# A change to a kernel

A Trainium2 kernel in Tile. Each change is traced through the code before it is run; then its result is given, and at the end why.

## The kernel

This version passes the check below. Parts that the changes do not touch are left out, as marked.

~~~python
import math
from contextlib import ExitStack
import concourse.bass as bass
import concourse.tile as tile
from concourse import mybir
from concourse.masks import make_causal_mask, make_identity
from concourse._compat import with_exitstack
F32 = mybir.dt.float32
BF16 = mybir.dt.bfloat16
F32R = mybir.dt.float32r
AF = mybir.ActivationFunctionType
ALU = mybir.AluOpType
AX = mybir.AxisListType
PSUM = bass.MemoryType.PSUM
P = 128
GT = 4
EPS_LN = 1e-5
@with_exitstack
def two_layer_sandwich(
    ctx: ExitStack,
    tc: tile.TileContext,
    x,
# ... lines 23 to 38 left out
):
    nc = tc.nc
    B, T, D = x.shape
    NT = B * T // P
    NG = NT // GT
    TB = T // P
    DC = D // P
    GW = GT * P
    H0 = f0_w1.shape[1]
    HC = H0 // P
    FF = f1_wg.shape[1]
    NS = FF // (4 * P)
    xf = x.flatten_outer_dims().rearrange("(t p) d -> p t d", p=P)
    of = out.flatten_outer_dims().rearrange("(t p) d -> p t d", p=P)
    keep = ctx.enter_context(tc.tile_pool(name="keep", bufs=1))
    ps_stack = ExitStack()
    ps = ps_stack.enter_context(tc.tile_pool(name="ps", bufs=2, space=PSUM))
    def ps_a(name):
        return ps.tile([P, 1024], F32, tag="a", name=name)
    def ps_t(name):
        return ps.tile([P, 512], F32, tag="t", name=name)
    def ps_o(name):
        return ps.tile([P, 512], F32, tag="o", name=name, bufs=4)
    ident = keep.tile([P, P], F32, tag="ident", name="ident")
    make_identity(nc, ident)
    cmask = keep.tile([P, P], F32, tag="cmask", name="cmask")
    make_causal_mask(nc, cmask, mask_val=-3.0e38)
    ones = keep.tile([P, P], F32, tag="ones", name="ones")
    nc.gpsimd.memset(ones, 1.0)
    eps_t = keep.tile([P, 1], F32, tag="eps", name="eps_t")
    nc.gpsimd.memset(eps_t, EPS_LN)
    x_sb = keep.tile([P, NT, D], F32, tag="x", name="x_sb")
    aw_stack, l0_stack, p0_stack = ExitStack(), ExitStack(), ExitStack()
    p0 = p0_stack.enter_context(tc.tile_pool(name="p0", bufs=1, side="right"))
    w0 = l0_stack.enter_context(tc.tile_pool(name="w0", bufs=1))
    s0 = l0_stack.enter_context(tc.tile_pool(name="s0", bufs=2))
    wq0 = p0.tile([P, DC, D], F32, tag="wq0", name="wq0")
    nc.scalar.dma_start(out=wq0, in_=a0_wq.rearrange("(c p) f -> p c f", p=P))
    wkv0 = p0.tile([P, DC, P], F32, tag="wkv0", name="wkv0")
    nc.scalar.dma_start(out=wkv0, in_=a0_wkv.rearrange("(c p) f -> p c f", p=P))
    bq0 = p0.tile([P, D], F32, tag="bq0", name="bq0")
    nc.scalar.dma_start(out=bq0, in_=a0_bq.partition_broadcast(P))
    bkv0 = p0.tile([P, P], F32, tag="bkv0", name="bkv0")
    nc.scalar.dma_start(out=bkv0, in_=a0_bkv.partition_broadcast(P))
    w1 = w0.tile([P, DC, H0], F32R, tag="w1", name="w1")
    w2 = w0.tile([P, DC, H0], F32R, tag="w2", name="w2")
    w3 = w0.tile([P, HC, D], F32R, tag="w3", name="w3")
    def big(name, dtype):
        return s0.tile([P, DC * H0], dtype, tag="raw", name=name)
    def load_x(t0, t1):
        for t in range(t0, t1):
            nc.sync.dma_start(out=x_sb[:, t, :], in_=xf[:, t, :])
    def load_w(src, name):
        raw = big(f"raw_{name}", F32)
        s = src.rearrange("(c p) f -> p c f", p=P)
        n, f = s.shape[1:]
        for c in range(0, n, max(1, n // DC)):
            e = min(n, c + max(1, n // DC))
            nc.sync.dma_start(
                out=raw[:, c * f : e * f].rearrange("p (c f) -> p c f", f=f), in_=s[:, c:e, :]
            )
        return raw
# ... lines 101 to 105 left out
    def ln_stats(pool, srcs, name):
        n = len(srcs)
        st = pool.tile([P, n, 6], F32, tag=f"st{n}", name=f"st_{name}")
        mv = pool.tile([P, n, 2], F32, tag=f"mv{n}", name=f"mv_{name}", bufs=4)
        rs = pool.tile([P, n], F32, tag=f"rs{n}", name=f"rs_{name}", bufs=4)
        for k, s in enumerate(srcs):
            nc.vector.bn_stats(out=st[:, k, :], in_=s)
            nc.vector.bn_aggr(out=mv[:, k, :], in_=st[:, k, :])
        nc.scalar.activation(rs, mv[:, :, 1], AF.Sqrt, bias=eps_t)
        nc.vector.reciprocal(rs, rs)
        return mv, rs
    def ln_apply(dst, src, mv, rs, k):
        nc.vector.tensor_scalar(
            dst, src, mv[:, k, 0:1], rs[:, k : k + 1], ALU.subtract, ALU.mult
        )
    def transpose4(src, pt):
        for c in range(4):
            nc.tensor.transpose(pt[:, c * P : (c + 1) * P], src[:, c * P : (c + 1) * P], ident)
    def ln_group_T(pool, g, dst, name):
        tiles = [x_sb[:, GT * g + k, :] for k in range(GT)]
        mv, rs = ln_stats(pool, tiles, name)
        for k in range(GT):
            xn = pool.tile([P, D], F32, tag="xn", name=f"xn_{name}_{k}")
            ln_apply(xn, tiles[k], mv, rs, k)
            pt = ps_t(f"pt_{name}_{k}")
            transpose4(xn, pt)
            nc.scalar.copy(
                dst[:, :, k * P : (k + 1) * P], pt.rearrange("p (c t) -> p c t", c=DC)
            )
    def ln_residual(pool, src, t, name):
        mv, rs = ln_stats(pool, [src], name)
        tmp = pool.tile([P, D], F32, tag="tmp", name=f"tmp_{name}")
        ln_apply(tmp, src, mv, rs, 0)
        nc.gpsimd.tensor_tensor(x_sb[:, t, :], x_sb[:, t, :], tmp, ALU.add)
    NGRP, HPG, HD = 4, 8, 16
    NA = NGRP * HPG
    full = [P, NGRP, HPG, HD]
    ln0, qs, kvs = {}, {}, {}
    def l0_stats(g, ks=range(GT)):
        srcs = [x_sb[:, GT * g + k, :] for k in ks]
        mv, rs = ln_stats(s0, srcs, f"a0_{g}_{ks[0]}")
        for n, k in enumerate(ks):
            ln0[GT * g + k] = (mv, rs, n)
    def l0_project(t):
        xn = s0.tile([P, D], F32, tag="xn", name=f"xna_{t}")
        ln_apply(xn, x_sb[:, t, :], *ln0.pop(t))
        pt = ps_o(f"pt_a0_{t}") if t < 3 * GT else ps_a(f"pt_a0_{t}")[:, :D]
        transpose4(xn, pt)
        xT = s0.tile([P, DC, P], F32, tag="xT", name=f"xT_{t}")
# ... lines 155 to 165 left out
        q = s0.tile([P, D], F32, tag="q", name=f"q_{t}", bufs=7)
        kv = s0.tile([P, NGRP, 2, HD], F32, tag="kv", name=f"kv_{t}", bufs=8)
# ... lines 168 to 177 left out
    def l0_attn(g):
        ts = [GT * g + k for k in range(GT)]
        sc = s0.tile([P, GT * NA, 1], F32, tag="sc", name=f"sc_{g}", bufs=1)
# ... lines 181 to 185 left out
        mx = s0.tile([P, GT * NA], F32, tag="mx", name=f"mx_{g}", bufs=1)
        nc.vector.tensor_reduce(mx, sc, AX.X, ALU.max)
        at = s0.tile([P, GT * NA, 1], F32, tag="at", name=f"at_{g}", bufs=1)
        nc.vector.tensor_tensor(at, sc, mx.unsqueeze(2), ALU.subtract)
        nc.scalar.activation(at, at, AF.Exp, scale=1.0 / math.sqrt(HD))
        sm = s0.tile([P, GT * NA], F32, tag="sm", name=f"sm_{g}", bufs=1)
# ... lines 192 to 205 left out
        mv, rs = ln_stats(s0, aos, f"ao_{g}")
# ... lines 207 to 209 left out
    NQC = H0
    def junk_tile(name):
        return s0.tile([P, 2, GW], F32, tag="hl", name=name, bufs=4).rearrange("p s t -> p (s t)").bitcast(BF16)
    def quant_sums(raw, name):
        part = s0.tile([P, DC], F32, tag="part", name=f"part_{name}")
        for c in range(DC):
            nc.scalar.activation(
                junk_tile(f"abs_{name}_{c}")[:, :NQC], raw[:, c * NQC : (c + 1) * NQC], AF.Abs,
                accum_out=part[:, c : c + 1],
            )
        return part
    def quant_limits(part, name, pt):
        nc.tensor.matmul(pt[:, :DC], ones, part, start=True, stop=True)
        tot = s0.tile([P, 1], F32, tag="tot", name=f"tot_{name}")
        nc.vector.tensor_reduce(tot, pt[:, :DC], AX.X, ALU.add)
        th = s0.tile([P, 2], F32, tag="th", name=f"th_{name}", bufs=3)
        half = 0.5 / (P * DC * NQC)
        nc.vector.tensor_scalar(th[:, 0:1], tot, half, 0.5e-8, ALU.mult, ALU.add)
        nc.vector.tensor_scalar(th[:, 1:2], th[:, 0:1], -1.0, None, ALU.mult)
        return th
    def quant_apply(wt, raw, th, c):
        w = raw[:, c * NQC : (c + 1) * NQC]
        neg = junk_tile(f"neg_{c}")[:, :NQC]
        nc.vector.tensor_scalar(neg, w, th[:, 1:2], None, ALU.is_lt)
        nc.vector.scalar_tensor_tensor(
            wt.rearrange("p c f -> p (c f)")[:, c * NQC : (c + 1) * NQC],
            w, th[:, 0:1], neg, ALU.is_gt, ALU.subtract,
        )
    def l0_xT_stats(g):
        mv, rs = ln_stats(s0, [x_sb[:, GT * g + k, :] for k in range(GT)], f"f0_{g}")
        xT = big(f"xTg_{g}", F32R)[:, : 2 * DC * GW].rearrange("p (s c t) -> p s c t", s=2, c=DC)
        return xT, mv, rs
    def l0_xT(g, k, xs, pt):
        xT, mv, rs = xs
        xn = s0.tile([P, D], F32, tag="xn", name=f"xnf_{g}_{k}")
        ln_apply(xn, x_sb[:, GT * g + k, :], mv, rs, k)
        transpose4(xn, pt)
        src = pt.rearrange("p (c t) -> p c t", c=DC)
        cols = slice(k * P, (k + 1) * P)
        nc.scalar.copy(xT[:, 0, :, cols], src)
        nc.vector.tensor_tensor(
            xT[:, 1, :, cols], src, xT[:, 0, :, cols].bitcast(F32), ALU.subtract
        )
    def l0_hidden(g, hc, xT):
        cols = slice(hc * P, (hc + 1) * P)
        pa = ps_a(f"ph0_{g}_{hc}")
        for half, wt in ((0, w1), (1, w2)):
# ... lines 257 to 262 left out
        h = s0.tile([P, GW], F32, tag="h", name=f"h0_{g}_{hc}")
        nc.scalar.activation(h, pa[:, :GW], AF.Sigmoid)
        nc.vector.tensor_tensor(h, h, pa[:, GW:], ALU.mult)
        hl = s0.tile([P, 2, GW], F32R, tag="hl", name=f"hl0_{g}_{hc}", bufs=4)
# ... lines 267 to 270 left out
    def l0_out(g, hc, hl):
# ... lines 272 to 279 left out
        if hc == HC - 1:
            po = pos0.pop(g)
            mv, rs = ln_stats(s0, po, f"f0o_{g}")
            for k in range(GT):
                tmp = s0.tile([P, D], F32, tag="xn", name=f"tmp_{g}_{k}")
# ... lines 285 to 287 left out
    with tc.manual_schedule(engines={mybir.EngineType.PE}):
# ... lines 289 to 319 left out
        LAG = 3
        pend = []
        for g in range(NG):
            nxt = None
            for hc in range(HC):
                pend.append((g, hc, l0_hidden(g, hc, xs[0])))
                if g == 0:
# ... lines 327 to 332 left out
                    if hc == 6:
                        p0_stack.close()
                        aw = aw_stack.enter_context(tc.tile_pool(name="aw", bufs=1, side="right"))
                        wq1 = aw.tile([P, DC, D], F32, tag="wq1", name="wq1")
                        wkv1 = aw.tile([P, DC, 256], F32, tag="wkv1", name="wkv1")
                        nc.sync.dma_start(out=wq1, in_=a1_wq.rearrange("(c p) f -> p c f", p=P))
                        nc.sync.dma_start(out=wkv1, in_=a1_wkv.rearrange("(c p) f -> p c f", p=P))
                if len(pend) > LAG:
                    l0_out(*pend.pop(0))
                if g + 1 < NG:
                    if hc == 1 and g > 0:
                        l0_attn(g + 1)
                    if hc == 6:
                        nxt = l0_xT_stats(g + 1)
                    if hc in (8, 9):
                        pt = ps_a(f"pt_f{g + 1}_{hc}")
                        for u in range(2):
                            l0_xT(g + 1, 2 * (hc - 8) + u, nxt, pt[:, u * D : (u + 1) * D])
            xs = nxt
        while pend:
            l0_out(*pend.pop(0))
    l0_stack.close()
    ps_stack.close()
    at_stack = ExitStack()
    wc_pool = at_stack.enter_context(tc.tile_pool(name="wc", bufs=1))
    s1 = at_stack.enter_context(tc.tile_pool(name="s1", bufs=2))
    ps1 = at_stack.enter_context(tc.tile_pool(name="ps1", bufs=3, space=PSUM))
    wc1 = wc_pool.tile([P, DC, D], F32, tag="wc1", name="wc1")
    cos_t = wc_pool.tile([P, TB, 32], F32, tag="cos", name="cos_t")
    sin_t = wc_pool.tile([P, TB, 32], F32, tag="sin", name="sin_t")
# ... lines 363 to 365 left out
    NH, NKV, DK = 16, 4, 32
    REP = NH // NKV
    QS = 1.0 / math.sqrt(DK)
    QK = D + NKV * DK
    NQ = T // GW
    def ring(name, dtype=F32, shape=(P, 1024)):
        return ps1.tile(list(shape), dtype, tag="a", name=name)
    identb = wc_pool.tile([P, P], BF16, tag="identb", name="identb")
    nc.vector.tensor_copy(identb, ident)
    cmaskb = wc_pool.tile([P, P], BF16, tag="cmaskb", name="cmaskb")
    nc.vector.tensor_copy(cmaskb, cmask)
    onesb = wc_pool.tile([P, P], BF16, tag="onesb", name="onesb")
    nc.gpsimd.memset(onesb, 1.0)
    blockb = wc_pool.tile([P, REP, DK], BF16, tag="blockb", name="blockb")
    nc.gpsimd.memset(blockb, 0.0)
    for r in range(REP):
        nc.gpsimd.memset(blockb[DK * r : DK * r + DK, r, :], 1.0)
    pms = []
    for k in range(3):
        pm = wc_pool.tile([P, GT, REP, DK], BF16, tag=f"pm{k}", name=f"pm{k}")
        nc.gpsimd.memset(pm, 0.0)
        pms.append(pm)
    n_pm = 0
    def in_pieces(m, name):
        nonlocal n_pm
        pm = pms[n_pm % 3]
        n_pm += 1
        r1 = s1.tile([P, GT, REP], F32, tag="r1", name=f"r1_{name}")
        nc.gpsimd.tensor_copy(pm[:, :, :, 0], m)
        nc.gpsimd.tensor_tensor(r1, m, pm[:, :, :, 0], ALU.subtract)
        nc.gpsimd.tensor_copy(pm[:, :, :, 1], r1)
        nc.gpsimd.tensor_tensor(pm[:, :, :, 2], r1, pm[:, :, :, 1], ALU.subtract)
        return pm
    def pieces_T(pm, name):
        pt = ring(f"pmt_{name}", BF16, (P, GT, P))
        for ii in range(GT):
            nc.tensor.transpose(pt[:, ii, :], pm[:, ii, :, :].rearrange("p r f -> p (r f)"), identb)
        mT = s1.tile([P, GW], BF16, tag="mT", name=f"mT_{name}", bufs=3)
        nc.scalar.copy(mT, pt.rearrange("p i t -> p (i t)"))
        return mT
    def transposed(src, pt, n=4):
        for c in range(n):
            nc.tensor.transpose(pt[:, c * P : (c + 1) * P], src[:, c * P : (c + 1) * P], ident)
    class Batch:
        pass
    class Task:
        pass
    def a1_start(b):
        st = Batch()
        st.b = b
        st.q, st.k, st.v = {}, {}, {}
        st.ln = [
            ln_stats(s1, [x_sb[:, b * TB + h * GT + k, :] for k in range(GT)], f"a1_{b}_{h}")
            for h in range(TB // GT)
        ]
        st.oT = {}
        return st
    def project_parts(st, i):
        nm = f"{st.b}_{i}"
        h = Task()
        G, ig = divmod(i, GT)
        cols = slice(ig * P, (ig + 1) * P)
        def first():
            if ig == 0:
                st.q[G] = [
                    s1.tile([P, REP, GW], F32R, tag="q4", name=f"q4_{nm}_{g}", bufs=7)
                    for g in range(NKV)
                ]
                st.k[G] = s1.tile([P, NKV, GW], F32R, tag="k4", name=f"k4_{nm}", bufs=3)
                st.v[G] = s1.tile([P, GT, NKV * DK], F32, tag="v", name=f"v_{nm}", bufs=3)
            mv, rs = st.ln[G]
            xn = s1.tile([P, D], F32, tag="xn", name=f"xn1_{nm}")
            ln_apply(xn, x_sb[:, st.b * TB + i, :], mv, rs, ig)
            pt = ring(f"pxt_{nm}")
            transposed(xn, pt)
            h.xT = s1.tile([P, DC, P], F32, tag="xT", name=f"xT1_{nm}", bufs=1)
            nc.scalar.copy(h.xT.rearrange("p c t -> p (c t)"), pt[:, :D])
        def second():
            pa = ring(f"pqkv1_{nm}")
            for c in range(DC):
                nc.tensor.matmul(
                    pa[:, :D], h.xT[:, c, :], wq1[:, c, :], start=(c == 0), stop=(c == DC - 1)
                )
            for c in range(DC):
                nc.tensor.matmul(
                    pa[:, D : D + 256], h.xT[:, c, :], wkv1[:, c, :],
                    start=(c == 0), stop=(c == DC - 1),
                )
            nc.scalar.copy(st.v[G][:, ig, :], pa[:, QK : QK + NKV * DK])
            nhk = QK // DK
            src = pa[:, :QK].rearrange("p (h f) -> p h f", f=DK)
            ra = s1.tile([P, nhk, DK], F32, tag="ra", name=f"ra_{nm}", bufs=1)
            nc.vector.tensor_tensor(
                ra, src, cos_t[:, i, :].unsqueeze(1).to_broadcast([P, nhk, DK]), ALU.mult
            )
            rb = s1.tile([P, nhk, DK], F32, tag="rb", name=f"rb_{nm}", bufs=1)
            half = [P, nhk, DK // 2]
            for par in range(2):
                nc.vector.tensor_tensor(
                    rb[:, :, par::2], src[:, :, 1 - par :: 2],
                    sin_t[:, i, par::2].unsqueeze(1).to_broadcast(half), ALU.mult,
                )
            nc.gpsimd.tensor_tensor(ra, ra, rb, ALU.add)
            hk = s1.tile([P, NKV, 4, DK], F32R, tag="hl", name=f"hk_{nm}", bufs=3)
            kin = ra[:, NH:, :].unsqueeze(2).to_broadcast([P, NKV, 2, DK])
            nc.scalar.copy(hk[:, :, 0:2, :], kin)
            nc.gpsimd.tensor_tensor(hk[:, :, 2:4, :], kin, hk[:, :, 0:2, :].bitcast(F32), ALU.subtract)
            h.hk = hk.bitcast(F32).rearrange("p k s f -> p (k s f)")
            h.ra = ra
            h.hq = [q_halves(0)]
        def q_halves(g):
            hq = s1.tile([P, REP, 2, 2, DK], F32R, tag="hl", name=f"hq_{nm}_{g}", bufs=3)
            qin = h.ra[:, g * REP : (g + 1) * REP, :]
            for s in range(2):
                nc.scalar.copy(hq[:, :, s, 0, :], qin)
            for s in range(2):
                nc.gpsimd.tensor_tensor(
                    hq[:, :, s, 1, :], qin, hq[:, :, s, 0, :].bitcast(F32), ALU.subtract
                )
            return hq.bitcast(F32).rearrange("p k s t f -> p (k s t f)")
        def third():
            pt = ring(f"pk4_{nm}")
            transposed(h.hk, pt)
            transposed(h.hq[0], pt[:, D:])
            h.hq += [q_halves(1), q_halves(2)]
            nc.scalar.copy(st.k[G][:, :, cols], pt[:, :D].rearrange("p (c t) -> p c t", c=NKV))
            nc.vector.tensor_copy(
                st.q[G][0][:, :, cols], pt[:, D:].rearrange("p (c t) -> p c t", c=REP)
            )
        def fourth():
            pt = ring(f"pq4_{nm}")
            transposed(h.hq[1], pt)
            transposed(h.hq[2], pt[:, D:])
            h.hq.append(q_halves(3))
            for u in range(2):
                src = pt[:, u * D : (u + 1) * D].rearrange("p (c t) -> p c t", c=REP)
                eng = nc.scalar.copy if u else nc.vector.tensor_copy
                eng(st.q[G][1 + u][:, :, cols], src)
        def fifth():
            pt = ring(f"pq5_{nm}")
            transposed(h.hq[3], pt)
            nc.vector.tensor_copy(
                st.q[G][3][:, :, cols], pt[:, :D].rearrange("p (c t) -> p c t", c=REP)
            )
        return [first, second, third, fourth, fifth]
    def two(pa, c0, c1):
        return pa.rearrange("p (e k) -> p e k", e=2)[:, :, c0:c1]
    def score_step(tk, ii, ch):
        st, g, i = tk.st, tk.g, GT * tk.Q + ii
        k0 = ch * GW
        k1 = min(k0 + GW, (i + 1) * P)
        w = k1 - k0
        diag = k1 == (i + 1) * P
        for pr in range(2):
            pa = ring(f"psc_{tk.nm}_{ii}_{ch}_{pr}")
            for e in range(2):
                nc.tensor.matmul(
                    pa[:, e * GW : e * GW + w],
                    st.q[tk.Q][g][:, 2 * pr + e, ii * P : (ii + 1) * P],
                    st.k[ch][:, g, :w], start=True, stop=True,
                )
            if diag:
                for e in range(2):
                    nc.tensor.matmul(
                        pa[:, e * GW + w - P : e * GW + w], identb, cmaskb, start=False, stop=True,
                        skip_group_check=True,
                    )
            nc.vector.tensor_reduce(
                tk.mx[:, ii, 2 * pr : 2 * pr + 2, ch], two(pa, 0, w), AX.X, ALU.max, negate=True,
            )
    def maxima(tk):
        if tk.Q == 0:
            m = tk.mx[:, :, :, 0]
        else:
            m = s1.tile([P, GT, REP], F32, tag="mfin", name=f"mfin_{tk.nm}")
            nc.vector.tensor_reduce(m, tk.mx[:, :, :, : tk.Q + 1], AX.X, ALU.min)
        tk.pm = in_pieces(m, tk.nm)
    def maxima_T(tk):
        tk.mT = pieces_T(tk.pm, tk.nm)
    def prob_step(tk, j):
        st, g = tk.st, tk.g
        jj = j - GT * tk.Q
        c0 = max(jj, 0) * P
        pas = [ring(f"pst_{tk.nm}_{j}_{pr}") for pr in range(2)]
        for r in range(REP):
            e = (r % 2) * GW
            nc.tensor.matmul(
                pas[r // 2][:, e + c0 : e + GW],
                st.k[j // GT][:, g, (j % GT) * P : (j % GT + 1) * P],
                st.q[tk.Q][g][:, r, c0:], start=True, stop=False,
            )
        for r in range(REP):
            rows = slice(DK * r, DK * r + DK)
            e = (r % 2) * GW
            nc.tensor.matmul(
                pas[r // 2][:, e + c0 : e + GW], onesb[rows, :], tk.mT[rows, c0:],
                start=False, stop=True,
            )
        for pr in range(2):
            p = s1.tile([P, 2, GW], F32, tag="pT", name=f"pT_{tk.nm}_{j}_{pr}", bufs=6)
            nc.scalar.activation(p[:, :, c0:], two(pas[pr], c0, GW), AF.Exp, scale=QS)
            if jj >= 0:
                nc.gpsimd.affine_select(
                    out=p[:, :, c0 : c0 + P], in_=p[:, :, c0 : c0 + P],
                    compare_op=ALU.is_ge, fill=0.0, base=0,
                    pattern=[[0, 2], [1, P]], channel_multiplier=-1,
                )
            tk.pT[j, pr] = p
    def value_step(tk, j):
        st, g = tk.st, tk.g
        c0 = max(j - GT * tk.Q, 0) * P
        last = GT * tk.Q + GT - 1
        if j == 0:
            tk.po = ps1.tile([P, 1024], F32, tag="o", name=f"po_{tk.nm}", bufs=1)
        for half, lhs in (
            (0, st.v[j // GT][:, j % GT, g * DK : (g + 1) * DK]), (GW, ones[:, :DK])
        ):
            for r in range(REP):
                nc.tensor.matmul(
                    tk.po[DK * r : DK * r + DK, half + c0 : half + GW], lhs,
                    tk.pT[j, r // 2][:, r % 2, c0:], start=(j == 0), stop=(j == last),
                )
        del tk.pT[j, 0], tk.pT[j, 1]
        if j == last:
            tk.os = s1.tile([P, 2, GW], F32, tag="os", name=f"os_{tk.nm}", bufs=1)
            nc.scalar.copy(tk.os.rearrange("p s q -> p (s q)"), tk.po)
    def normalize_parts(tk):
        st = tk.st
        def first():
            pt = ring(f"psum_{tk.nm}")
            transposed(tk.os[:, 1, :], pt)
            rq = s1.tile([P, GT, REP], F32, tag="rq", name=f"rq_{tk.nm}")
            nc.vector.reciprocal(
                rq, pt[:, :GW].rearrange("p (i r f) -> p i r f", i=GT, r=REP)[:, :, :, 0]
            )
            tk.pr = in_pieces(rq, f"s{tk.nm}")
        def second():
            tk.rT = pieces_T(tk.pr, f"s{tk.nm}")
        def third():
            if tk.g == 0:
                st.oT[tk.Q] = s1.tile([P, NKV, GW], F32, tag="oT", name=f"oT_{tk.nm}", bufs=1)
            pb = ring(f"prb_{tk.nm}")
            nc.tensor.matmul(
                pb[:, :GW], blockb.rearrange("p r f -> p (r f)"), tk.rT, start=True, stop=True
            )
            nc.vector.tensor_tensor(st.oT[tk.Q][:, tk.g, :], tk.os[:, 0, :], pb[:, :GW], ALU.mult)
        return [first, second, third]
    def output_parts(st, Q):
        def part(i2):
            nm = f"{st.b}_{Q}_{i2}"
            py = ring(f"py_{nm}")
            for ii in (i2, i2 + 1):
                half = py[:, (ii - i2) * D : (ii - i2 + 1) * D]
                for c in range(DC):
                    nc.tensor.matmul(
                        half, st.oT[Q][:, c, ii * P : (ii + 1) * P], wc1[:, c, :],
                        start=(c == 0), stop=(c == DC - 1),
                    )
            ys = [py[:, k * D : (k + 1) * D] for k in range(2)]
            mv, rs = ln_stats(s1, ys, f"y_{nm}")
            for k in range(2):
                xt = x_sb[:, st.b * TB + GT * Q + i2 + k, :]
                tmp = s1.tile([P, D], F32, tag="xn", name=f"tmpy_{nm}_{k}")
                ln_apply(tmp, ys[k], mv, rs, k)
                nc.gpsimd.tensor_tensor(xt, xt, tmp, ALU.add)
        return [lambda: part(0), lambda: part(2)]
    tasks = []
    for b in range(B):
        for Q in range(NQ):
            for g in range(NKV):
                tk = Task()
                tk.b, tk.Q, tk.g, tk.n, tk.nm = b, Q, g, len(tasks), f"{b}_{Q}_{g}"
                tk.pT = {}
                tasks.append(tk)
    batches = {}
    def batch(b):
        if b not in batches:
            batches[b] = a1_start(b)
        return batches[b]
    due = {}
    def later(step, parts, apart=1):
        for k, f in enumerate(parts):
            due.setdefault(step + k * apart, []).append(f)
    w1a = None
    wg, wu = {}, {}
    wgv = f1_wg.rearrange("(c p) f -> p c f", p=P)
    wuv = f1_wu.rearrange("(c p) f -> p c f", p=P)
    def load_gate_up(pool, S):
        cols = slice(S * 4 * P, (S + 1) * 4 * P)
        for d, src, n in ((wg, wgv, "wg"), (wu, wuv, "wu")):
            d[S] = pool.tile([P, DC, 4 * P], F32, tag=f"{n}{S}", name=f"{n}{S}")
            nc.sync.dma_start(out=d[S], in_=src[:, :, cols])
    with tc.manual_schedule(engines={mybir.EngineType.PE}):
        for i in range(GT):
            for f in project_parts(batch(0), i):
                f()
        s_steps = [
            (tk, ii, ch)
            for tk in tasks for ii in range(GT) for ch in range(tk.Q + 1)
        ]
        t_steps = [(tk, j) for tk in tasks for j in range(GT * tk.Q + GT)]
        LEAD = 2
        pos = 0
        def scores_up_to(n):
            nonlocal pos
            while pos < min(n, len(s_steps)):
                tk, ii, ch = s_steps[pos]
                if ii == 0 and ch == 0:
                    tk.st = batch(tk.b)
                    tk.mx = s1.tile([P, GT, REP, NQ], F32, tag="mxs", name=f"mxs_{tk.nm}", bufs=3)
                score_step(tk, ii, ch)
                pos += 1
                if pos == len(s_steps) or s_steps[pos][0] is not tk:
                    maxima(tk)
        s_end, n = {}, 0
        for tk in tasks:
            n += GT * (tk.Q + 1)
            s_end[tk.n] = n
        scores_up_to(s_end[0])
        maxima_T(tasks[0])
        t0 = 0
        n_proj = GT
        for tk in tasks:
            quad = tk.n // NKV
            if tk.n % NKV in (1, 2) and quad + 1 < B * NQ:
                nb, nQ = divmod(quad + 1, NQ)
                for k in range(2):
                    i = GT * nQ + 2 * (tk.n % NKV - 1) + k
                    at = t0 + k * GT * (tk.Q + 1) // 2 - 2
                    due.setdefault(at, []).append(
                        lambda nb=nb, i=i, at=at: later(at + 1, project_parts(batch(nb), i))
                    )
            t0 += GT * (tk.Q + 1)
        prev = []
        def values(step):
            ptk, pj = prev.pop(0)
            value_step(ptk, pj)
            if pj == GT * ptk.Q + GT - 1:
                parts = normalize_parts(ptk)
                if ptk.g == NKV - 1:
                    parts = parts + output_parts(ptk.st, ptk.Q)
                later(step + 1, parts)
        for step, (tk, j) in enumerate(t_steps):
            for f in due.pop(step, []):
                f()
            nxt = tasks[tk.n + 1] if tk.n + 1 < len(tasks) else None
            if nxt is not None:
                left = GT * (tk.Q + 1) - 1 - j
                want = s_end[nxt.n] - max(0, (left - LEAD)) * (nxt.Q + 1) // (tk.Q + 1)
                before = pos
                scores_up_to(want)
                if before < s_end[nxt.n] <= pos:
                    later(step + 1, [lambda nxt=nxt: maxima_T(nxt)])
            if len(prev) > 1:
                values(step)
            prob_step(tk, j)
            prev.append((tk, j))
            if step == len(t_steps) - 3 * GT * NQ:
                aw_stack.close()
                w1a = ctx.enter_context(tc.tile_pool(name="w1a", bufs=1, side="right"))
                load_gate_up(w1a, 0)
        n = len(t_steps)
        while prev:
            values(n)
            n += 1
        while due:
            step = min(due)
            for f in due.pop(step):
                f()
    at_stack.close()
    ps = ctx.enter_context(tc.tile_pool(name="ps2", bufs=2, space=PSUM))
    def ps_o(name):
        return ps.tile([P, 512], F32, tag="o", name=name)
    w1b = ctx.enter_context(tc.tile_pool(name="w1b", bufs=1))
    s2 = ctx.enter_context(tc.tile_pool(name="s2", bufs=2))
    for S in range(1, NS):
        load_gate_up(w1b, S)
    wd = w1b.tile([P, NS * 4, D], F32, tag="wd", name="wd")
    wdv = f1_wd.rearrange("(f p) d -> p f d", p=P)
    for S in range(NS):
        nc.sync.dma_start(out=wd[:, 4 * S : 4 * S + 4, :], in_=wdv[:, 4 * S : 4 * S + 4, :])
    def f1_hidden(g, S, xT):
        nm = f"{g}_{S}"
        h = s2.tile([P, 4, GW], F32, tag=f"h{S}", name=f"h1_{nm}", bufs=1)
        ab = s2.tile([P, 4, GW], F32, tag="ab", name=f"ab_{nm}", bufs=1)
        for j in range(4):
            cols = slice(j * P, (j + 1) * P)
            pa = ps_a(f"ph1_{nm}_{j}")
            for half, wt in ((0, wg[S]), (1, wu[S])):
                for c in range(DC):
                    nc.tensor.matmul(
                        pa[:, half * GW : (half + 1) * GW], wt[:, c, cols], xT[:, c, :],
                        start=(c == 0), stop=(c == DC - 1),
                    )
            sg = s2.tile([P, GW], F32, tag="sg", name=f"sg1_{nm}_{j}")
            nc.scalar.activation(sg, pa[:, :GW], AF.Sigmoid)
            nc.vector.tensor_tensor(sg, sg, pa[:, :GW], ALU.mult)
            nc.vector.tensor_tensor(h[:, j, :], sg, pa[:, GW:], ALU.mult)
            nc.scalar.activation(ab[:, j, :], h[:, j, :], AF.Abs)
        g1 = s2.tile([P, 3, GW], BF16, tag="g1", name=f"g1_{nm}", bufs=1)
        g2 = s2.tile([P, 2, GW], BF16, tag="g2", name=f"g2_{nm}", bufs=1)
        g3 = s2.tile([P, GW], BF16, tag="g3", name=f"g3_{nm}", bufs=1)
        nc.vector.tensor_tensor(g1, ab[:, 0:3, :], ab[:, 1:4, :], ALU.is_ge)
        nc.vector.tensor_tensor(g2, ab[:, 0:2, :], ab[:, 2:4, :], ALU.is_ge)
        nc.vector.tensor_tensor(g3, ab[:, 0, :], ab[:, 3, :], ALU.is_ge)
        sa = s2.tile([P, 2, GW], BF16, tag="sa", name=f"sa_{nm}", bufs=1)
        sb = s2.tile([P, 2, GW], BF16, tag="sb", name=f"sb_{nm}", bufs=1)
        nc.vector.tensor_tensor(sa, g1[:, 0:2, :], g2, ALU.add)
        nc.vector.tensor_tensor(sb, g1[:, 1:3, :], g2, ALU.add)
        nc.vector.tensor_tensor(sa[:, 0, :], sa[:, 0, :], g3, ALU.add)
        nc.vector.tensor_tensor(sa[:, 1, :], sa[:, 1, :], g1[:, 0, :], ALU.subtract)
        nc.vector.tensor_tensor(sb[:, 0, :], g1[:, 2, :], sb[:, 0, :], ALU.subtract)
        nc.vector.tensor_tensor(sb[:, 1, :], sb[:, 1, :], g3, ALU.add)
        for j, (s, lim, op) in enumerate((
            (sa[:, 0, :], 2.0, ALU.is_ge), (sa[:, 1, :], 1.0, ALU.is_ge),
            (sb[:, 0, :], 0.0, ALU.is_ge), (sb[:, 1, :], 1.0, ALU.is_le),
        )):
            nc.vector.scalar_tensor_tensor(h[:, j, :], s, lim, h[:, j, :], op, ALU.mult)
        return h
    def f1_out(g, k, hs):
        t = GT * g + k
        po = ps_o(f"po1_{g}_{k}")
        for S in range(NS):
            for j in range(4):
                nc.tensor.matmul(
                    po, hs[S][:, j, k * P : (k + 1) * P], wd[:, 4 * S + j, :],
                    start=(S == 0 and j == 0), stop=(S == NS - 1 and j == 3),
                )
        ln_residual(s2, po, t, f"f1_{g}_{k}")
        nc.sync.dma_start(out=of[:, t, :], in_=x_sb[:, t, :])
    def f1_xT(g):
        xT = s2.tile([P, DC, GW], F32, tag="xTg", name=f"xTg1_{g}", bufs=1)
        ln_group_T(s2, g, xT, f"f1_{g}")
        return xT
    xT = f1_xT(0)
    for g in range(NG):
        hs = [f1_hidden(g, S, xT) for S in range(NS)]
        for k in range(GT):
            f1_out(g, k, hs)
            if k == 1 and g + 1 < NG:
                xT = f1_xT(g + 1)
def kernel(
    L0_attn_x, L0_attn_Wq, L0_attn_bq, L0_attn_Wkv, L0_attn_bkv, L0_ffn_w1, L0_ffn_w2,
    L0_ffn_w3, L1_attn_q_w, L1_attn_kv_w, L1_attn_c_w, L1_ffn_w_gate, L1_ffn_w_up,
    L1_ffn_w_down,
):
    import numpy as np
    import concourse.bacc as bacc
    from concourse.bass_utils import run_bass_kernel_spmd
    def lay(a):
        return np.ascontiguousarray(a)
    def hidden_columns(w):
        w = np.asarray(w)
        d, f = w.shape
        return lay(w.reshape(d, f // 512, 128, 4).transpose(0, 1, 3, 2).reshape(d, f))
    t_len, dk = np.shape(L0_attn_x)[1], 32
    pairs = np.arange(dk // 2, dtype=np.float32)
    freqs = np.float32(1.0) / np.float32(10000.0) ** (np.float32(2.0) * pairs / np.float32(dk))
    ang = np.arange(t_len, dtype=np.float32)[:, None] * freqs[None, :]
    cos, sin = np.cos(ang), np.sin(ang)
    ins = {
        "x": lay(L0_attn_x),
        "a0_wq": lay(L0_attn_Wq),
        "a0_bq": lay(L0_attn_bq),
        "a0_wkv": lay(L0_attn_Wkv),
        "a0_bkv": lay(L0_attn_bkv),
        "f0_w1": lay(np.asarray(L0_ffn_w1).T),
        "f0_w2": lay(np.asarray(L0_ffn_w2).T),
        "f0_w3": lay(np.asarray(L0_ffn_w3).T),
        "a1_wq": lay(np.asarray(L1_attn_q_w).T),
        "a1_wkv": lay(np.asarray(L1_attn_kv_w).T),
        "a1_wc": lay(np.asarray(L1_attn_c_w).T),
        "f1_wg": hidden_columns(L1_ffn_w_gate),
        "f1_wu": hidden_columns(L1_ffn_w_up),
        "f1_wd": lay(hidden_columns(np.asarray(L1_ffn_w_down).T).T),
        "rope_cos": lay(np.repeat(cos, 2, axis=1).astype(np.float32)),
        "rope_sin": lay(np.stack([-sin, sin], axis=-1).reshape(t_len, dk).astype(np.float32)),
    }
    nc = bacc.Bacc("TRN2", target_bir_lowering=False, num_devices=1)
    arrays, args = {}, []
    for name, a in ins.items():
        arrays[f"in_{name}"] = a
        args.append(
            nc.dram_tensor(f"in_{name}", a.shape, mybir.dt.from_np(a.dtype), kind="ExternalInput").ap()
        )
    shape = tuple(np.shape(L0_attn_x))
    args.append(nc.dram_tensor("out", shape, F32, kind="ExternalOutput").ap())
    with tile.TileContext(nc) as tc:
        two_layer_sandwich(tc, *args)
    r = run_bass_kernel_spmd(nc, [arrays], core_ids=[0])
    return r.results[0]["out"]
~~~

## The check

Each version is built for the chip and then run in the instruction-level simulator with its race detector on. The run must end, and the outputs must be finite and agree with the reference within bounds. A version can fail by a data race, a semaphore race, a deadlock, NaN or inf, wrong values, a read of memory that it has not written, or a refusal by the build. The simulator fills memory that was never written with NaN and refuses most reads of bytes that still belong to an earlier tile. Tile gives a tile its slot at its first write; tiles of one tag take their slots in the order in which the code first writes them, while other ready work may be reordered; a deadlock over slots is found when the kernel is built.

## Change 1, to the kernel above

~~~diff
--- before.py
+++ after.py
@@ -55,14 +55,10 @@
     ps = ps_stack.enter_context(tc.tile_pool(name="ps", bufs=2, space=PSUM))
     def ps_a(name):
         return ps.tile([P, 1024], F32, tag="a", name=name)
-    def ps_t(name):
-        return ps.tile([P, 512], F32, tag="t", name=name)
     def ps_o(name):
         return ps.tile([P, 512], F32, tag="o", name=name, bufs=4)
     ident = keep.tile([P, P], F32, tag="ident", name="ident")
     make_identity(nc, ident)
-    cmask = keep.tile([P, P], F32, tag="cmask", name="cmask")
-    make_causal_mask(nc, cmask, mask_val=-3.0e38)
     ones = keep.tile([P, P], F32, tag="ones", name="ones")
     nc.gpsimd.memset(ones, 1.0)
     eps_t = keep.tile([P, 1], F32, tag="eps", name="eps_t")
@@ -121,17 +117,6 @@
     def transpose4(src, pt):
         for c in range(4):
             nc.tensor.transpose(pt[:, c * P : (c + 1) * P], src[:, c * P : (c + 1) * P], ident)
-    def ln_group_T(pool, g, dst, name):
-        tiles = [x_sb[:, GT * g + k, :] for k in range(GT)]
-        mv, rs = ln_stats(pool, tiles, name)
-        for k in range(GT):
-            xn = pool.tile([P, D], F32, tag="xn", name=f"xn_{name}_{k}")
-            ln_apply(xn, tiles[k], mv, rs, k)
-            pt = ps_t(f"pt_{name}_{k}")
-            transpose4(xn, pt)
-            nc.scalar.copy(
-                dst[:, :, k * P : (k + 1) * P], pt.rearrange("p (c t) -> p c t", c=DC)
-            )
     def ln_residual(pool, src, t, name):
         mv, rs = ln_stats(pool, [src], name)
         tmp = pool.tile([P, D], F32, tag="tmp", name=f"tmp_{name}")
@@ -356,7 +341,7 @@
     at_stack = ExitStack()
     wc_pool = at_stack.enter_context(tc.tile_pool(name="wc", bufs=1))
     s1 = at_stack.enter_context(tc.tile_pool(name="s1", bufs=2))
-    ps1 = at_stack.enter_context(tc.tile_pool(name="ps1", bufs=3, space=PSUM))
+    ps1 = ctx.enter_context(tc.tile_pool(name="ps1", bufs=3, space=PSUM))
     wc1 = wc_pool.tile([P, DC, D], F32, tag="wc1", name="wc1")
     cos_t = wc_pool.tile([P, TB, 32], F32, tag="cos", name="cos_t")
     sin_t = wc_pool.tile([P, TB, 32], F32, tag="sin", name="sin_t")
@@ -373,6 +358,8 @@
     identb = wc_pool.tile([P, P], BF16, tag="identb", name="identb")
     nc.vector.tensor_copy(identb, ident)
     cmaskb = wc_pool.tile([P, P], BF16, tag="cmaskb", name="cmaskb")
+    cmask = s1.tile([P, D], F32, tag="xn", name="cmask")[:, :P]
+    make_causal_mask(nc, cmask, mask_val=-3.0e38)
     nc.vector.tensor_copy(cmaskb, cmask)
     onesb = wc_pool.tile([P, P], BF16, tag="onesb", name="onesb")
     nc.gpsimd.memset(onesb, 1.0)
@@ -400,7 +387,7 @@
         pt = ring(f"pmt_{name}", BF16, (P, GT, P))
         for ii in range(GT):
             nc.tensor.transpose(pt[:, ii, :], pm[:, ii, :, :].rearrange("p r f -> p (r f)"), identb)
-        mT = s1.tile([P, GW], BF16, tag="mT", name=f"mT_{name}", bufs=3)
+        mT = s1.tile([P, GW], BF16, tag="mT", name=f"mT_{name}")
         nc.scalar.copy(mT, pt.rearrange("p i t -> p (i t)"))
         return mT
     def transposed(src, pt, n=4):
@@ -414,10 +401,7 @@
         st = Batch()
         st.b = b
         st.q, st.k, st.v = {}, {}, {}
-        st.ln = [
-            ln_stats(s1, [x_sb[:, b * TB + h * GT + k, :] for k in range(GT)], f"a1_{b}_{h}")
-            for h in range(TB // GT)
-        ]
+        st.ln = {}
         st.oT = {}
         return st
     def project_parts(st, i):
@@ -433,12 +417,15 @@
                 ]
                 st.k[G] = s1.tile([P, NKV, GW], F32R, tag="k4", name=f"k4_{nm}", bufs=3)
                 st.v[G] = s1.tile([P, GT, NKV * DK], F32, tag="v", name=f"v_{nm}", bufs=3)
+                st.ln[G] = ln_stats(
+                    s1, [x_sb[:, st.b * TB + i + k, :] for k in range(GT)], f"a1_{nm}"
+                )
             mv, rs = st.ln[G]
             xn = s1.tile([P, D], F32, tag="xn", name=f"xn1_{nm}")
             ln_apply(xn, x_sb[:, st.b * TB + i, :], mv, rs, ig)
             pt = ring(f"pxt_{nm}")
             transposed(xn, pt)
-            h.xT = s1.tile([P, DC, P], F32, tag="xT", name=f"xT1_{nm}", bufs=1)
+            h.xT = s1.tile([P, DC, P], F32, tag="xT", name=f"xT1_{nm}")
             nc.scalar.copy(h.xT.rearrange("p c t -> p (c t)"), pt[:, :D])
         def second():
             pa = ring(f"pqkv1_{nm}")
@@ -562,7 +549,7 @@
                 start=False, stop=True,
             )
         for pr in range(2):
-            p = s1.tile([P, 2, GW], F32, tag="pT", name=f"pT_{tk.nm}_{j}_{pr}", bufs=6)
+            p = s1.tile([P, 2, GW], F32, tag="pT", name=f"pT_{tk.nm}_{j}_{pr}", bufs=4)
             nc.scalar.activation(p[:, :, c0:], two(pas[pr], c0, GW), AF.Exp, scale=QS)
             if jj >= 0:
                 nc.gpsimd.affine_select(
@@ -656,46 +643,91 @@
             d[S] = pool.tile([P, DC, 4 * P], F32, tag=f"{n}{S}", name=f"{n}{S}")
             nc.sync.dma_start(out=d[S], in_=src[:, :, cols])
     with tc.manual_schedule(engines={mybir.EngineType.PE}):
+        parts = [project_parts(batch(0), i) for i in range(GT)]
+        parts[0][0]()
         for i in range(GT):
-            for f in project_parts(batch(0), i):
-                f()
+            if i + 1 < GT:
+                parts[i + 1][0]()
+            parts[i][1]()
+            if i > 0:
+                for f in parts[i - 1][2:]:
+                    f()
+        for f in parts[GT - 1][2:]:
+            f()
         s_steps = [
             (tk, ii, ch)
             for tk in tasks for ii in range(GT) for ch in range(tk.Q + 1)
         ]
         t_steps = [(tk, j) for tk in tasks for j in range(GT * tk.Q + GT)]
-        LEAD = 2
+        first, s_end, n = {}, {}, 0
+        for tk in tasks:
+            first[tk.n] = n
+            n += GT * (tk.Q + 1)
+            s_end[tk.n] = n
         pos = 0
-        def scores_up_to(n):
+        done = {(0, i) for i in range(GT)}
+        def scores_up_to(n, step):
             nonlocal pos
             while pos < min(n, len(s_steps)):
                 tk, ii, ch = s_steps[pos]
+                assert (tk.b, GT * tk.Q + ii) in done
                 if ii == 0 and ch == 0:
                     tk.st = batch(tk.b)
                     tk.mx = s1.tile([P, GT, REP, NQ], F32, tag="mxs", name=f"mxs_{tk.nm}", bufs=3)
                 score_step(tk, ii, ch)
                 pos += 1
-                if pos == len(s_steps) or s_steps[pos][0] is not tk:
+                if pos == s_end[tk.n]:
                     maxima(tk)
-        s_end, n = {}, 0
-        for tk in tasks:
-            n += GT * (tk.Q + 1)
-            s_end[tk.n] = n
-        scores_up_to(s_end[0])
-        maxima_T(tasks[0])
-        t0 = 0
-        n_proj = GT
+                    later(step + 1, [lambda: maxima_T(tk)])
+        RATE, AHEAD = 4.0 / 3.0, 2
+        def wanted(step):
+            return max(
+                math.ceil(s_end[tk.n] - RATE * max(0, first[tk.n] - AHEAD - step))
+                for tk in tasks
+            )
+        scores_up_to(s_end[0], -2)
+        for f in due.pop(-1):
+            f()
         for tk in tasks:
             quad = tk.n // NKV
-            if tk.n % NKV in (1, 2) and quad + 1 < B * NQ:
+            if tk.n % NKV == 1 and quad + 1 < B * NQ:
                 nb, nQ = divmod(quad + 1, NQ)
-                for k in range(2):
-                    i = GT * nQ + 2 * (tk.n % NKV - 1) + k
-                    at = t0 + k * GT * (tk.Q + 1) // 2 - 2
-                    due.setdefault(at, []).append(
-                        lambda nb=nb, i=i, at=at: later(at + 1, project_parts(batch(nb), i))
-                    )
-            t0 += GT * (tk.Q + 1)
+                starts, apart = ((-2, 0, 1, 3), (0, 1, 2, 3, 4))
+                if tk.Q > 0:
+                    starts, apart = ((-2, 3, 8, 13), (0, 1, 3, 4, 5))
+                for k in range(GT):
+                    at, i = first[tk.n] + starts[k], GT * nQ + k
+                    hold = []
+                    def begin(nb=nb, i=i, hold=hold):
+                        hold.extend(project_parts(batch(nb), i))
+                        hold[0]()
+                    def finish(nb=nb, i=i, hold=hold):
+                        hold[4]()
+                        done.add((nb, i))
+                    later(at, [begin])
+                    for m in (1, 2, 3):
+                        later(at + apart[m], [lambda hold=hold, m=m: hold[m]()])
+                    later(at + apart[4], [finish])
+        f1_first = Task()
+        def f1_begin():
+            nonlocal w1a
+            aw_stack.close()
+            w1a = ctx.enter_context(tc.tile_pool(name="w1a", bufs=1, side="right"))
+            load_gate_up(w1a, 0)
+            f1_first.xT = w1a.tile([P, DC, GW], F32, tag="xT0", name="xTg1_0")
+            f1_first.mv, f1_first.rs = ln_stats(s1, [x_sb[:, k, :] for k in range(GT)], "f1_0")
+        def f1_tile(k):
+            xn = s1.tile([P, D], F32, tag="xn", name=f"xnf1_{k}")
+            ln_apply(xn, x_sb[:, k, :], f1_first.mv, f1_first.rs, k)
+            pt = ring(f"ptf1_{k}")
+            transposed(xn, pt)
+            nc.scalar.copy(
+                f1_first.xT[:, :, k * P : (k + 1) * P],
+                pt[:, :D].rearrange("p (c t) -> p c t", c=DC),
+            )
+        later(len(t_steps) - 3 * GT * NQ, [f1_begin])
+        for k in range(GT):
+            later(len(t_steps) - GT * NQ + k, [lambda k=k: f1_tile(k)])
         prev = []
         def values(step):
             ptk, pj = prev.pop(0)
@@ -704,38 +736,23 @@
                 parts = normalize_parts(ptk)
                 if ptk.g == NKV - 1:
                     parts = parts + output_parts(ptk.st, ptk.Q)
-                later(step + 1, parts)
+                later(step, parts)
         for step, (tk, j) in enumerate(t_steps):
+            prob_step(tk, j)
+            if prev:
+                values(step)
+            prev.append((tk, j))
+            scores_up_to(wanted(step), step)
             for f in due.pop(step, []):
                 f()
-            nxt = tasks[tk.n + 1] if tk.n + 1 < len(tasks) else None
-            if nxt is not None:
-                left = GT * (tk.Q + 1) - 1 - j
-                want = s_end[nxt.n] - max(0, (left - LEAD)) * (nxt.Q + 1) // (tk.Q + 1)
-                before = pos
-                scores_up_to(want)
-                if before < s_end[nxt.n] <= pos:
-                    later(step + 1, [lambda nxt=nxt: maxima_T(nxt)])
-            if len(prev) > 1:
-                values(step)
-            prob_step(tk, j)
-            prev.append((tk, j))
-            if step == len(t_steps) - 3 * GT * NQ:
-                aw_stack.close()
-                w1a = ctx.enter_context(tc.tile_pool(name="w1a", bufs=1, side="right"))
-                load_gate_up(w1a, 0)
-        n = len(t_steps)
-        while prev:
-            values(n)
-            n += 1
+        values(len(t_steps))
         while due:
             step = min(due)
             for f in due.pop(step):
                 f()
     at_stack.close()
-    ps = ctx.enter_context(tc.tile_pool(name="ps2", bufs=2, space=PSUM))
-    def ps_o(name):
-        return ps.tile([P, 512], F32, tag="o", name=name)
+    def ps_a(name):
+        return ring(name)
     w1b = ctx.enter_context(tc.tile_pool(name="w1b", bufs=1))
     s2 = ctx.enter_context(tc.tile_pool(name="s2", bufs=2))
     for S in range(1, NS):
@@ -782,9 +799,8 @@
         )):
             nc.vector.scalar_tensor_tensor(h[:, j, :], s, lim, h[:, j, :], op, ALU.mult)
         return h
-    def f1_out(g, k, hs):
+    def f1_out(g, k, hs, po):
         t = GT * g + k
-        po = ps_o(f"po1_{g}_{k}")
         for S in range(NS):
             for j in range(4):
                 nc.tensor.matmul(
@@ -795,13 +811,26 @@
         nc.sync.dma_start(out=of[:, t, :], in_=x_sb[:, t, :])
     def f1_xT(g):
         xT = s2.tile([P, DC, GW], F32, tag="xTg", name=f"xTg1_{g}", bufs=1)
-        ln_group_T(s2, g, xT, f"f1_{g}")
+        tiles = [x_sb[:, GT * g + k, :] for k in range(GT)]
+        mv, rs = ln_stats(s2, tiles, f"f1_{g}")
+        for k in range(GT):
+            xn = s2.tile([P, D], F32, tag="xn", name=f"xnf1_{g}_{k}")
+            ln_apply(xn, tiles[k], mv, rs, k)
+            if k % 2 == 0:
+                pt = ps_a(f"ptf1_{g}_{k}")
+            half = pt[:, (k % 2) * D : (k % 2 + 1) * D]
+            transpose4(xn, half)
+            nc.scalar.copy(
+                xT[:, :, k * P : (k + 1) * P], half.rearrange("p (c t) -> p c t", c=DC)
+            )
         return xT
-    xT = f1_xT(0)
+    xT = f1_first.xT
     for g in range(NG):
         hs = [f1_hidden(g, S, xT) for S in range(NS)]
         for k in range(GT):
-            f1_out(g, k, hs)
+            if k % 2 == 0:
+                po = ps_a(f"po1_{g}_{k}")
+            f1_out(g, k, hs, po[:, (k % 2) * D : (k % 2 + 1) * D])
             if k == 1 and g + 1 < NG:
                 xT = f1_xT(g + 1)
 def kernel(
~~~

### Trace

1. Hunks in order.
   - `ps_t`, `ln_group_T` and the `keep` copy of `cmask` go. `ps1` moves from `at_stack` to `ctx`.
   - `cmask` becomes a slice of an `s1` tile, tag "xn". Tag "mT" goes from 3 to 2 slots, "xT" from 1 to 2, "pT" from 6 to 4. "ra", "rb" (1) and "hl" (3) keep their counts.
   - Layer-1 statistics move into `first`.
   - The opening projections are interleaved. Score pacing becomes `wanted`, and projections are spread by `starts` and `apart`.
   - `f1_begin` and `f1_tile` build the first FFN input as `xT0` in `w1a`. `values` lags by one step.
   - The last phase uses `ring` in place of the `ps2` pool, with two halves per tile.

2. Shapes. `D` = 512, from `dst[:, :, ...]` and the 512-wide halves. `t < 3 * GT` and the ring sizes suggest NT = 16, B = 2, NQ = 2. These are inferences, used only for counts.

3. PSUM. `ps1` holds three 1024-wide fp32 tiles (6 banks) and "o" (2 banks), 8 in all. `ps_stack.close()` comes before it, and no `ps2` is opened. The FFN halves of `po` and `pt` are each exactly one 2 KiB bank, so a `start=True` in one half clears no bits of the other; the Trainium skill's PSUM page puts the zero region at one bank. This closes.

4. SBUF in attention, bytes per partition.
   - `keep`: 512 + 512 + 32 + 32768 = 33824. `wc`: 8192 + 2048 + 1024 + 3072 = 14336.
   - `s1`: q4 57344, k4 24576, v 6144, xn 4096, xT 4096, ra and rb 5120, hl 6144, pT 16384, os 4096, oT 8192, mT 2048, mxs 384, small tiles 1216, making 139840.
   - `w1a`: 24576. The total is 212576 against about 208 KiB, the usable figure on the Trainium skill's SBUF page. It fits by about 250.

5. The FFN phase, if FF = 2048: 33824 + 24576 + 81920 + 71680 + 768 = 212768. It fits by about 60. FF is not printed, so this stays conditional.

6. Is `cmask` written before it is read? `make_causal_mask(nc, cmask, ...)` precedes `nc.vector.tensor_copy(cmaskb, cmask)`, and the next "xn" tile comes later. Closed.

7. Does "pT" with 4 slots suffice? `prob_step` at j writes two while the two of j-1 live; `values(step)` then reads j-1, before `prob_step` at j+1. Four are enough.

8. Is the lambda `lambda: maxima_T(tk)` bound too late? It would be if one call crossed a task end. `wanted` gives 8 at step 2, 10, 11, 12 at step 5, 14, 15, 16 at step 8, 18 at step 9, 24 at step 14. Every task end is hit exactly, so the loop exits with the right `tk`. The `assert` also holds: score position 16 runs at step 9, after tile 4's `finish` at step 6, and tiles 5, 6, 7 finish at 8, 9, 11 before steps 10, 12, 13.

9. "mT" with 2 slots at step 9: the normalizing `rT` of task 1 takes the slot that task 1's `mT` left, then task 3's `mT` waits for `third` at step 10. That holds one ring tile; the two others serve `prob_step` and the scores. With slots drawn from a free pool this proceeds.

10. Now the opening projections. The calls run: `first` 0, `first` 1, `second` 0, `first` 2, `second` 1, then `third`, `fourth`, `fifth` of 0. In the old loop all five parts of tile 0 came before tile 1.
    - `second` 0 writes ra0, rb0, hk0 and hq0_0.
    - `second` 1 writes ra1, rb1, hk1 and hq1_0.
    - `third` 0 writes hq0_1 and hq0_2; `fourth` 0 writes hq0_3.

11. Is "hl" itself stuck? hk0, hq0_0 and hk1 fill three slots. hq1_0 waits for the transposes in `third` 0, which PE reaches. Afterwards hq0_1, hq0_2 and hq0_3 pass through one slot in turn, each freed by its own transposes. Taken alone, this runs.

12. Who still reads ra0 when ra1 is written? `ra = s1.tile([P, nhk, DK], F32, tag="ra", ..., bufs=1)` has one slot, and `h.ra = ra` is kept. `qin = h.ra[:, g * REP : (g + 1) * REP, :]` is read by `q_halves(1)` and `q_halves(2)` in `third` 0 and `q_halves(3)` in `fourth` 0. So the first write of ra1, in `second` 1, waits until hq0_1, hq0_2 and hq0_3 are filled.

13. Can those three be filled first? They share tag "hl" with hk1 and hq1_0, and the code writes those two earlier, in `second` 1. First writes of a tag keep code order, so hq0_1 comes after hk1. hk1 is filled by `nc.scalar.copy(hk[:, :, 0:2, :], kin)`, and `kin` is a view of ra1.

14. The cycle: ra1 needs ra0's slot; ra0 is released after hq0_1 to hq0_3; hq0_1 follows hk1 in "hl"; hk1 reads ra1. Reordering of other ready work does not break it, since every edge is a data read, a single slot or the tag order. "xT" received a second slot for this interleaving; "ra" did not.

15. The later schedule repeats it. With `starts` (-2, 0, 1, 3) from step 4, tile 6 runs `second` at step 6 while tile 5 runs `fourth` at step 7, so hq of tile 5, group 3, follows hk of tile 6 while still reading tile 5's `ra`. The pair of tiles 4 and 5 escapes: both fall on step 5, with `fourth` of tile 4 appended first.

16. Remaining places. `x_sb[:, k, :]` for `f1_begin` at step 72 is final after batch 0's first output parts, long before. `f1_first.mv` is read before `at_stack.close()`. l0_attn, l0_hidden, l0_out and l0_project are partly left out; the change does not edit their bodies.

17. Weighing: the narrow space totals fit as added, and the "mT" wait resolves. The single "ra" slot against the order of "hl" closes a cycle already at the second projected tile, before any score runs. The forecast is a deadlock over slots, found when the kernel is built.

Verdict before the run: it deadlocks (chance of passing: 14 in 100).

### Result

The version deadlocked.

~~~text
DeadlockException: Deadlock detected!
Tile xn1_0_5_3219 (needed by I-3220, InstTensorScalarPtr from kernel.py::114) is waiting for a slot of tag 'xn' of pool 's1' (bufs=2); all of that tag's slots are held by xn1_0_3_2686, xn1_0_4_3071.
Tile ra_0_1_2629 (needed by I-2630, InstTensorTensor from kernel.py::445) is waiting for a slot of tag 'ra' of pool 's1' (bufs=1); all of that tag's slots are held by ra_0_0_2596.
If the tiles on a line above must be live at the same time, raise bufs= for their tag or give some of them another tag.
  line 882, in kernel: with tile.TileContext(nc) as tc:
~~~

## Trying a fix

Step 14 names this cycle: `ra_0_1_2629` waits for the one "ra" slot, held by `ra_0_0_2596`. Step 15's repeat at tiles 5 and 6 needs the same cure. Each `fourth` must precede the next `second`; a second slot's 2560 bytes exceed step 4's spare of about 250.

~~~diff
--- before.py
+++ after.py
@@ -649,8 +649,10 @@
             if i + 1 < GT:
                 parts[i + 1][0]()
+            if i > 0:
+                parts[i - 1][2]()
+                parts[i - 1][3]()
             parts[i][1]()
             if i > 0:
-                for f in parts[i - 1][2:]:
-                    f()
+                parts[i - 1][4]()
         for f in parts[GT - 1][2:]:
             f()
@@ -693,5 +695,5 @@
             if tk.n % NKV == 1 and quad + 1 < B * NQ:
                 nb, nQ = divmod(quad + 1, NQ)
-                starts, apart = ((-2, 0, 1, 3), (0, 1, 2, 3, 4))
+                starts, apart = ((-2, 0, 2, 4), (0, 1, 2, 3, 4))
                 if tk.Q > 0:
                     starts, apart = ((-2, 3, 8, 13), (0, 1, 3, 4, 5))
~~~

Every `q_halves` of a tile now precedes the next tile's `hk` in "hl", so "ra" frees without needing its successor. Live "hl" tiles stay at three. With the inferred sizes, tiles 6 and 7 finish at steps 10 and 12, before their scores at 12 and 13, so the `assert` holds. The left risks are the about 250 spare bytes and a hidden wait among the ring and "mT" slots; both look closed. Chance of passing: 78 in 100.

The patched version passed the check.

The pass confirms that the slot cycle is gone and that the `assert` holds; the patched version was not run on a chip. It does not prove the byte totals, or either hunk alone. The patch cures the fault for the check. It gives up running `second` of a tile ahead of the previous tile's `third` and `fourth` in the opening. Later, tiles 6 and 7 start one step later. "must precede" holds only while "ra" has one slot and the "hl" tiles keep their shared tag. No other printed place needs mending.

## Why change 1 failed

The deciding rule is Tile's, stated in the check: tiles of one tag are first written in code order. The filling of a tile that has to wait in that order can be the last read of a buffer in a one-slot tag. Then no tile whose filling needs the next owner of that slot may stand ahead of it in its own tag.

Before the change, `for f in project_parts(batch(0), i): f()` finished one tile's parts before the next tile's began, which kept these lines safe.

On a chip. The build stops while the instructions are being ordered, so no program exists and nothing reaches a chip.

The trace in hindsight. The forecast of a deadlock was right, and steps 12 to 14 decided it. Recounting gives the same 212576 and 212768 bytes from the sizes as inferred, and score ends 8, 12, 16 and 24 at steps 2, 5, 8 and 14. Steps 2 and 5 rest on inferred sizes, and step 5 says so.

The "xn" wait in the message was not foreseen; it likely follows from the stalled PE order. The patched version keeps the slot counts of "mT" and "ra", so its pass agrees with the wait of step 9 resolving. It also agrees with the totals fitting, without proving the sums. The second place, step 15, was mended by the new `starts` in the same try, so no run shows whether it would have deadlocked alone.

To carry over. When a loop is interleaved so that one tile's stage runs before the previous tile's later stages, list every buffer kept across stages, such as `h.ra`, and check its slot count against its last reader. Then check whether that reader fills a tag whose code order puts a tile needing the new buffer first.
